# A change to a kernel

A Trainium2 kernel in Tile. Each change is traced through the code before it is run; then its result is given, and at the end why.

## The inputs

From the reference program:

~~~python
kernel_name = 'mk_gnn_resnorm_d1_gnn_r16_c835c6'
~~~

The reference program's inputs, by name, type and shape:

~~~text
x: float32 [6250, 256]
src: int32 [100000]
dst: int32 [100000]
edge_attr_32: float32 [100000, 32]
edge_type_3: int32 [100000]
L0_gnn_weights: float32 [3, 3, 256, 256]
L0_gnn_roots: float32 [3, 256, 256]
L0_gnn_biases: float32 [3, 256]
L0_gnn_edge_w: float32 [32, 256]
L0_gnn_edge_b: float32 [256]
~~~

## The kernel

This version passes the check below. Parts that the changes do not touch are left out, as marked.

~~~python
from contextlib import ExitStack
import concourse.bass as bass
import concourse.tile as tile
from concourse import mybir
from concourse.masks import make_identity
from concourse._compat import with_exitstack
F32 = mybir.dt.float32
BF = mybir.dt.bfloat16
I32 = mybir.dt.int32
AF = mybir.ActivationFunctionType
ALU = mybir.AluOpType
AX = mybir.AxisListType
# ... lines 13 to 20 left out
def general_path(
# ... lines 22 to 31 left out
    edge_w: bass.AP,
    edge_b: bass.AP,
    out: bass.AP,
):
    nc = tc.nc
    P = 128
    N, D = x.shape
    E, A = edge_attr.shape
    L, R = weights.shape[:2]
    NT = (N + P - 1) // P
    NP = NT * P
    K = R * NP
    HI = K // P
# ... lines 45 to 49 left out
    A1 = A + 1
    W = A + 3
# ... lines 52 to 54 left out
    const = ctx.enter_context(tc.tile_pool(name="const", bufs=1))
# ... lines 56 to 69 left out
    ident_b = const.tile([P, P], BF, name="ident_b")
# ... lines 71 to 80 left out
    before = const.tile([P, P], F32, name="before")
    nc.vector.tensor_scalar(before, rel, 0.0, None, op0=ALU.is_gt)
    after = const.tile([P, P], F32, name="after")
    nc.vector.tensor_scalar(after, rel, 0.0, None, op0=ALU.is_lt)
# ... lines 85 to 90 left out
    ew_sb = const.tile([A1, D], F32, name="ew_sb")
    nc.scalar.dma_start(ew_sb[:A, :], edge_w)
    nc.scalar.dma_start(ew_sb[A:A1, :], edge_b[None, :])
# ... lines 94 to 103 left out
    GA = 8
    with tc.tile_pool(name="keys", bufs=1) as keys, tc.tile_pool(name="hot", bufs=3) as hot, \
            tc.tile_pool(name="hist", bufs=1, space=PSUM) as hist_p:
# ... lines 107 to 111 left out
        for c0 in range(0, width, 2048):
            c1 = min(width, c0 + 2048)
            zeroed.append(nc.sync.dma_start(flat[:, c0:c1], zero[:, :c1 - c0]))
# ... lines 115 to 131 left out
        lo = keys.tile([EP, ET], BF, name="lo")
        nc.vector.tensor_copy(lo, lo_i)
        hi = keys.tile([EP, ET], BF, name="hi")
# ... lines 135 to 141 left out
        iota_b = keys.tile([P, HI if HI > P else P], BF, name="iota_b")
        nc.gpsimd.iota(iota_b, pattern=[[1, iota_b.shape[1]]], base=0, channel_multiplier=0,
                       allow_small_or_imprecise_dtypes=True)
        before_b = keys.tile([P, P], BF, name="before_b")
        nc.vector.tensor_copy(before_b, before)
        def one_hots(t0, g):
            oh_lo = hot.tile([EP, GA, P], BF, name="oh_lo")
            nc.vector.tensor_tensor(oh_lo[:, :g], iota_b[:EP, None, :P].to_broadcast([EP, g, P]),
                                    lo[:, t0:t0 + g, None].to_broadcast([EP, g, P]), op=ALU.is_equal)
            oh_hi = hot.tile([EP, GA, HI], BF, name="oh_hi")
            nc.vector.tensor_tensor(oh_hi[:, :g], iota_b[:EP, None, :HI].to_broadcast([EP, g, HI]),
                                    hi[:, t0:t0 + g, None].to_broadcast([EP, g, HI]), op=ALU.is_equal)
# ... lines 154 to 171 left out
        while step < HI:
# ... lines 173 to 176 left out
        nc.tensor.matmul(first_p, before, count, start=True, stop=False)
        nc.tensor.matmul(first_p, ones, cur, start=False, stop=True)
        first = keys.tile([P, HI], F32, name="first")
        nc.vector.tensor_copy(first, first_p)
        used_p = hist_p.tile([P, HI], F32, name="used_p")
        nc.tensor.matmul(used_p, ident, first, start=True, stop=False, skip_group_check=True)
# ... lines 183 to 185 left out
        with tc.tile_pool(name="rank", bufs=3) as rank, \
                tc.tile_pool(name="rank_p", bufs=2, space=PSUM) as rank_p:
            for t0 in range(0, ET, GA):
                g = min(GA, ET - t0)
                rec = rank.tile([EP, GA, W], F32, name="rec", bufs=4)
                nc.sync.dma_start(rec[:, :g, :A],
                                  edge_attr.rearrange("(p t) a -> p t a", p=EP)[:, t0:t0 + g, :])
                nc.scalar.activation(rec[:, :g, A:], meta[:, t0:t0 + g, :], AF.Copy)
                oh_lo, oh_hi = one_hots(t0, g)
                for h0 in range(0, g, 4):
                    h = min(4, g - h0)
                    row_p = rank_p.tile([P, 4, P], F32, name="row_p")
                    for i in range(h):
                        c = t0 + h0 + i
                        nc.tensor.matmul(row_p[:, i, :EP], lo[:, c:c + 1].to_broadcast([EP, P]),
# ... lines 201 to 204 left out
                    same = rank.tile([EP, 4, P], BF, name="same")
                    nc.vector.tensor_tensor(
                        same[:, :h, :EP], row_p[:EP, :h, :EP],
                        lo[:, t0 + h0:t0 + h0 + h, None].to_broadcast([EP, h, EP]), op=ALU.is_equal)
                    nc.vector.tensor_mul(same[:, :h, :EP], same[:, :h, :EP],
                                         before_b[:EP, None, :EP].to_broadcast([EP, h, EP]))
                    for i0 in range(0, h, 2):
                        n = min(2, h - i0)
                        at_p = rank_p.tile([EP, 2, HI], F32, name="at_p")
                        for i in range(i0, i0 + n):
# ... lines 215 to 217 left out
                            nc.tensor.matmul(used_p, oh_lo[:, j, :], oh_hi[:, j, :], start=False,
                                             stop=(t0 + j == ET - 1), skip_group_check=True)
# ... lines 220 to 228 left out
                for i in range(g):
# ... lines 230 to 234 left out
                    puts.append(put)
    with tc.tile_pool(name="prep1", bufs=1) as prep1, tc.tile_pool(name="prep", bufs=3) as prep, \
            tc.tile_pool(name="prep_p", bufs=2, space=PSUM) as prep_p:
# ... lines 238 to 270 left out
        done = prep1.tile([P, 1], F32, name="done")
        nc.vector.tensor_scalar(done, row_f, 0.0, None, op0=ALU.is_gt)
        for c0 in range(0, T, 200):
            c1 = min(T, c0 + 200)
            to_p = prep_p.tile([P, 200, 2], F32, name="to_p")
            for t0 in range(c0, c1, 4):
                h = min(4, c1 - t0)
                oh = prep.tile([P, 4, P], F32, name="oh_seg")
                nc.vector.tensor_tensor(oh[:, :h], iota_f[:, None, :].to_broadcast([P, h, P]),
                                        seg[:, t0:t0 + h, None].to_broadcast([P, h, P]), op=ALU.is_equal)
# ... lines 281 to 288 left out
            nc.vector.tensor_scalar(row_i[:, c0:c1], row_s[:, :c1 - c0], done, nowhere,
# ... lines 290 to 292 left out
    edge = ctx.enter_context(tc.tile_pool(name="edge", bufs=3))
# ... lines 294 to 297 left out
    def edge_phase(l, x_rows, readers):
        with tc.tile_pool(name=f"edge_p{l}", bufs=3, space=PSUM) as edge_p:
            last, puts = None, []
            for t0 in range(0, T, 2):
                if t0 % GA == 0:
                    g = min(GA, T - t0)
                    at = edge.tile([A1, GA, P], F32, name="at", bufs=2)
                    nc.sync.dma_start(at[:, :g, :].rearrange("a g p -> a (g p)"),
                                      attr_t[:, t0 * P:(t0 + g) * P])
                xs = edge.tile([P, 2, D], F32, name="xs", bufs=2)
                ew_p = edge_p.tile([P, 2, D], F32, name="ew_p")
                for i in range(2):
# ... lines 310 to 313 left out
                    nc.tensor.matmul(ew_p[:, i, :], at[:, t % GA, :], ew_sb, start=True, stop=True)
                oh = edge.tile([P, 2, P], F32, name="oh")
                nc.vector.tensor_tensor(oh, iota_f[:, None, :].to_broadcast([P, 2, P]),
                                        seg[:, t0:t0 + 2, None].to_broadcast([P, 2, P]), op=ALU.is_equal)
# ... lines 318 to 322 left out
                for i in range(2):
                    if last is None:
# ... lines 325 to 331 left out
                for i in range(2):
# ... lines 333 to 338 left out
                    puts.append(put)
# ... lines 340 to 345 left out
    def node_phase(l, w_sb, x_in, x_out, puts):
        loads = []
        rows = sums.rearrange("(r c p) d -> c p r d", r=R, p=P)
        with tc.tile_pool(name=f"node_p{l}", bufs=2, space=PSUM) as node_p:
            for c in range(NT):
                n = P if c < NT - 1 else NLAST
                h = node.tile([P, R, D], F32, name="h", bufs=2)
                loads.append(nc.sync.dma_start(h, rows[c]))
                after_all(loads[-1], puts)
                hs = node.tile([P, R, D], F32, name="hs")
                nc.vector.tensor_mul(hs, h, inv[:, c::NT, None].to_broadcast([P, R, D]))
# ... lines 357 to 370 left out
                if x_out is not None:
# ... lines 372 to 380 left out
                nc.scalar.activation(std, mv[:, 1:2], AF.Sqrt, bias=eps)
# ... lines 382 to 393 left out
def ordered_path(ctx, tc, x, attr_laid, A, weights, roots, biases, edge_w, edge_b, out, src, src_i, seg, place_i, consts, x_root,
                 first_rows, nodes, meta, flag, keep, filled, ready_ats):
    nc = tc.nc
    P = 128
    N, D = x.shape
    E = src.shape[0]
    L, R = weights.shape[:2]
# ... lines 401 to 403 left out
    U = T // 2
    assert OCT * A == P
# ... lines 406 to 413 left out
    order, _, _, least, most = schedule(N, E, 1, 0)
    reach = []
    for u, (lo, hi) in enumerate(zip(least, most)):
        if u < order[0]:
            reach.append((ASIDE + lo, ASIDE + hi))
        elif lo // RING == hi // RING:
            reach.append((lo % RING, hi % RING))
        else:
            reach.append((0, RING - 1))
# ... lines 423 to 426 left out
    oh_all = [dram.tile([P, 4 * WK], BF, name=f"oh_all{q}") for q in range(-(-U // 2))]
# ... lines 428 to 430 left out
    early_pool = only.enter_context(tc.tile_pool(name="first", bufs=1, side="right"))
    ew_sb, bias, seed = staged(x_root)
    blank = early_pool.tile([P, D + 2], F32, name="blank")
# ... lines 434 to 436 left out
    zero, eps, full_ones = filled
    def zero_acc(n0, n1):
        nc.scalar.activation(acc[:, :, :, n0:n1], zero[:, :, None, None].to_broadcast([P, DC + 1, R, n1 - n0]), AF.Copy)
# ... lines 440 to 443 left out
    def zero_rows():
        for rows_of in x_mid:
            nc.sync.dma_start(rows_of[N - P:N, :], x_all[:, NT - 1, :])
    src_r = big.tile(list(src_i.shape), I32, name="src_r")
# ... lines 448 to 450 left out
    edge = ctx.enter_context(tc.tile_pool(name="edge", bufs=2))
# ... lines 452 to 456 left out
    r_pool = ctx.enter_context(tc.tile_pool(name="r_p", bufs=1, space=PSUM))
    def load_x(c0):
        n = min(6, NT - 1 - c0)
        if n > 0:
            nc.scalar.dma_start(x_all[:, c0:c0 + n, :], x[c0 * P:(c0 + n) * P, :].rearrange("(c p) d -> p c d", p=P))
        if c0 + 6 >= NT - 1:
            last = N - (NT - 1) * P
            nc.scalar.dma_start(x_all[:last, NT - 1, :], x[N - last:, :])
    def load_root(l):
        r_sb = wpool.tile([P, DC, D], F32, name="r_sb")
        nc.sync.dma_start(r_sb, roots[l].rearrange("(c p) e -> p c e", p=P))
        b_sb = wpool.tile([P, D], F32, name="b_sb")
        nc.sync.dma_start(b_sb, biases[l:l + 1, :].to_broadcast([P, D]))
        return r_sb, b_sb
    def load_at(g):
        if g in ready_ats:
            return ready_ats.pop(g)
        at = early_pool.tile([P, GROUP // 2, P], F32, name="at", bufs=2)
# ... lines 475 to 483 stand in the diff
    class_f = early_pool.tile([P, zt], F32, name="class_f")
    rank = early_pool.tile([P, zt], BF, name="rank")
    aside = early_pool.tile([P, 3 * SETTLE], F32, name="aside")
    slot_f = early_pool.tile([P, 3 * SETTLE], F32, name="slot_f")
    over_f = early_pool.tile([P, 3 * SETTLE], F32, name="over_f")
    iota_c = early_pool.tile([P, classes], BF, name="iota_c")
    before = early_pool.tile([P, P], BF, name="before")
    total = early_pool.tile([P, 4, classes], BF, name="total")
    hots, seats = {}, {}
    taken_by = schedule(N, E, 1, 0)[1]
    sort_at = [SORT_AT + 1]
    while len(sort_at) <= -(-zt // 3):
        sort_at.append(min(p for p in range(sort_at[-1] + SORT_EVERY, U)
                           if not any(s <= p <= s + 4 for s in taken_by)))
    it_is = [0]
    def sort_begin():
        mine = src_i[:, :zt]
        nc.gpsimd.iota(iota_c, pattern=[[1, classes]], base=0, channel_multiplier=0, allow_small_or_imprecise_dtypes=True)
# ... lines 502 to 512 left out
    def sort_clear(j, n):
        t0, t1 = classes * j // n, classes * (j + 1) // n
        nc.sync.dma_start(table[t0 * P:t1 * P, :].rearrange("(t p) w -> p t w", p=P)[FILLED:],
                          blank[FILLED:, None, :].to_broadcast([P - FILLED, t1 - t0, D + 2]))
# ... lines 517 to 520 left out
    def sort_hot(g):
        hots[g] = early_pool.tile([P, 3, classes], BF, name="sort_hot")
        nc.vector.tensor_copy(total[:, 0], total[:, 3])
        for i, t in enumerate(tiles_in(g)):
            nc.vector.tensor_scalar(hots[g][:, i], iota_c, class_f[:, t:t + 1], None, op0=ALU.is_equal)
            nc.vector.tensor_add(total[:, i + 1], total[:, i], hots[g][:, i])
    def sort_count(g):
# ... lines 528 to 531 left out
        nc.tensor.matmul(flat, full_ones, total[:, :n].rearrange("p t w -> p (t w)"), start=False, stop=True)
# ... lines 533 to 545 left out
    def sort_end():
        most_p = o_pool.tile([P, 2, D], F32, name="o_p")
        crowd = early_pool.tile([P, 3], F32, name="crowd")
        nc.vector.tensor_reduce(crowd[:, 0:1], rank, AX.X, ALU.max)
        nc.tensor.transpose(most_p[:1, 0, :P], crowd[:, 0:1], ident)
        nc.tensor.matmul(most_p[:1, 1, :classes], full_ones[:, 0:1], total[:, len(tiles_in(-(-zt // 3) - 1))],
# ... lines 552 to 567 left out
        if it in sort_at[:-1]:
# ... lines 569 to 573 left out
    def find_rows(k):
        mine = src_i[:, 2 * order[0]:2 * (order[0] + EARLY)]
        to, of, here, back = ((src_r, src_i, N - P, N), (src_e, mine, N - 2 * P, N - P))[k // 4]
# ... lines 577 to 583 left out
    def load_came():
        e = 2 * P * order[0]
        nc.sync.dma_start(came_i.rearrange("p t e -> p (t e)"),
                          src[e:e + 2 * EARLY * P][None, :].to_broadcast([P, 2 * EARLY * P]))
# ... lines 588 to 600 left out
    def open_late():
# ... lines 602 to 604 left out
        ident_b = late_pool.tile([P, P], BF, name="ident_b")
        nc.vector.tensor_copy(ident_b, ident)
    def layer(l, r_sb, b_sb, ats, early, ready, pools):
        h_pool = pools.enter_context(tc.tile_pool(name="h_p", bufs=2, space=PSUM))
        ew_pool = pools.enter_context(tc.tile_pool(name="ew_p", bufs=OCT // 2, space=PSUM))
        share = 2 if l > 0 else 1
        order, starts, moved, _, _ = schedule(N, E, share, l)
        steps = len(order)
        fetched = [u for u in order if u < ZU]
        nth = {u: g for g, u in enumerate(fetched)}
# ... lines 615 to 622 left out
        xs, ew_ps, ohs, h_ps, h_ss, o_ps, rs = {}, {}, {}, {}, {}, {}, {}
        x0s, mvs, oh_bs, t_ss, places = {}, {}, {}, {}, []
        r_next, ats_next, early_next = (None, None), {}, {}
        at_qs, wide = {}, {}
        seen, h_bank, hot, waiting, summed = [0], {}, {}, [], {}
        (ew_ss, oh_ls, zone), ready_next = ready, ({}, {}, {})
        def first_of(p, n):
            return p == 0 or order[p - 1] // n != order[p] // n
        def opens(u):
            p = order.index(u)
            return p == 0 or span_of[order[p - 1]] != span_of[u]
        def closes(u):
            p = order.index(u)
            return p == steps - 1 or span_of[order[p + 1]] != span_of[u]
        def gather(u):
            if u >= ZU:
                return
            p = order.index(u)
            if p < (EARLY if l else FIRST):
                xs[u // 2] = early[u // 2]
            else:
                if first_of(p, 2):
# ... lines 645 to 666 left out
        def pairs_of(q):
            return range((tiles_of(q) + 1) // 2)
        def tiles_of(q):
            return lots[q - ZU // 2][2] if 2 * q >= ZU else 2 * min(2, U - 2 * q)
        def rows_of(u, i):
            return xs[u // 2][:, u % 2, i, :]
        def load_ew(q, into=None):
# ... lines 674 to 683 left out
            n = len(pairs_of(q))
            into = ew_ss if into is None else into
            into[q] = late_pool.tile([P, 2, 2, D], F32, name="ew_s", bufs=3)
            nc.sync.dma_start(into[q][:, :n].rearrange("p k i d -> p (k i d)"), ew_all[q][:, :n * 2 * D])
        def load_oh(q, into=None):
# ... lines 689 to 691 left out
            into = oh_ls if into is None else into
            into[q] = late_pool.tile([P, 4, WK], BF, name="oh_l", bufs=3)
            nc.sync.dma_start(into[q][:, :n].rearrange("p t w -> p (t w)"), oh_all[q][:, :n * WK])
        def keep_ew(q):
            n = len(pairs_of(q))
            if 2 * q < Z:
                there = early_pool.tile([P, 2, 2, D + 2], F32, name="keep", bufs=KEEP)
                nc.scalar.activation(there[:, :, :, :D], ew_ps[q], AF.Copy)
# ... lines 700 to 702 left out
            ew_s = early_pool.tile([P, 2, 2, D + 2], F32, name="keep", bufs=KEEP).rearrange("p k i w -> p (k i w)")
            ew_s = ew_s[:, :4 * D].rearrange("p (k i d) -> p k i d", k=2, i=2)
            nc.scalar.activation(ew_s[:, :n], ew_ps[q][:, :n], AF.Copy)
            nc.sync.dma_start(ew_all[q][:, :n * 2 * D], ew_s[:, :n].rearrange("p k i d -> p (k i d)"))
        def seed_ew(q):
            n = len(pairs_of(q))
            ew_ps[q] = ew_pool.tile([P, 2, 2, D], F32, name="ew_p")
            if 2 * q >= ZU:
                row_in = zone[q].bitcast(BF).rearrange("p k i w -> p (k i) w")
                for i in range(tiles_of(q)):
                    nc.tensor.matmul(ew_ps[q][:, 0].rearrange("p i d -> p (i d)")[:, i * P:(i + 1) * P],
                                     row_in[:, i, 2 * D + 3:2 * D + 4].to_broadcast([P, P]), ident_b,
                                     start=(i == 0), stop=(i == tiles_of(q) - 1), skip_group_check=True)
                return
            if l > 0:
                nc.scalar.activation(ew_ps[q][:, :n], ew_ss[q][:, :n], AF.Copy)
                return
            if len(ew_ps) > OCT // 2:
                nc.scalar.activation(ew_ps[q][:, :n], seed[:, None, None, :].to_broadcast([P, n, 2, D]), AF.Copy)
        def choose(q):
            n = tiles_of(q)
            hot[q] = late_pool.tile([P, 4, P], F32, name="hot", bufs=2)
            nc.vector.tensor_scalar(hot[q][:, :n].rearrange("p i e -> p (i e)"),
                                    ew_ps[q][:, 0].rearrange("p i d -> p (i d)")[:, :n * P],
                                    node_i[:, 0:1], None, op0=ALU.is_equal)
        def expand(q):
            _, b, n = lots[q - ZU // 2]
# ... lines 730 to 748 stand in the diff
                early_next[u // 2] = room(rooms)[:, :, :, :D]
            gather_pair(nc, early_next[u // 2], x_mid[l][:N, :], src_e, u, order[0], hold=hold_early)
        def complete(q):
            for k in pairs_of(q):
                rest = (r_pool if k else o_pool).tile([P, 2, D], F32, name="r_p" if k else "o_p")
                for i in range(2):
                    nc.tensor.matmul(rest[:, i, :], came[:, 4 * q + 2 * k + i - 2 * order[0], :], x_all[:, 1, :],
                                     start=True, stop=True)
                nc.vector.tensor_add(xs[q][:, k], rest, xs[q][:, k])
        def weigh(q, pairs=None):
            pairs = pairs_of(q) if pairs is None else pairs
            n = 1 if tiles_of(q) == 1 else 2
            there = xs[q][:, pairs.start:pairs.stop, :n]
            nc.vector.tensor_mul(there, ew_ps[q][:, pairs.start:pairs.stop, :n], there)
            nc.scalar.activation(there, there, AF.Relu)
        def weigh_last(q, k):
            for i in range(2):
                there = xs[q][:, k, i, :]
                nc.vector.tensor_mul(there, ew_ps[q][:, k, i, :], there)
                nc.scalar.activation(there, there, AF.Relu)
        def one_hot(q):
# ... lines 770 to 775 left out
            for i in reversed(range(n)):
                at = zone[q][:, i // 2, i % 2, D:D + 1] if q in zone else seg[:, 4 * q + i:4 * q + i + 1]
                nc.vector.tensor_scalar(hots_of[:, i, :].rearrange("p (a b) -> p a b", a=4), iota_w[:, :, :P // 4], at, None,
                                        op0=ALU.is_equal)
            if l == 0:
                oh_bs[q] = early_pool.tile([P, 4, WK], BF, name="oh_b", bufs=3)
# ... lines 782 to 786 left out
        def reduce(u):
# ... lines 788 to 790 left out
            first = opens(u) and part == 0
            if first:
# ... lines 793 to 797 left out
            if turned(span, last):
                for i in range(n):
                    t = u % 2 * 2 + i
                    if l == 0 and u // 2 in wide:
                        summed[u, i] = nc.tensor.matmul(h_p[:w, :D + 1], ohs[u // 2][:, t, :], wide[u // 2][:, u % 2, i, :],
                                         start=(i == 0 and first), stop=(i == n - 1 and closes(u)), skip_group_check=True)
                        continue
                    summed[u, i] = nc.tensor.matmul(h_p[:w, :D], ohs[u // 2][:, t, :], rows_of(u, i),
                                     start=(i == 0 and first), stop=(i == n - 1 and closes(u)), skip_group_check=True)
                    if l == 0:
                        summed[u, i] = nc.tensor.matmul(h_p[:w, D:D + 1], oh_bs[u // 2][:, t, :], full_ones[:, 0:1],
                                         start=False, stop=(i == n - 1 and closes(u)), skip_group_check=True)
                return
            for i in range(n):
                for d in range(CH):
                    summed[u, i] = nc.tensor.matmul(h_p[:, d * w:(d + 1) * w],
                                     rows_of(u, i)[:, d * P:(d + 1) * P] if d < DC else full_ones,
                                     (ohs if d < DC else oh_bs)[u // 2][:, u % 2 * 2 + i, :],
                                     start=(i == 0 and d == 0 and first), stop=(i == n - 1 and closes(u)), skip_group_check=True)
# ... lines 817 to 821 left out
        def turn(span):
# ... lines 823 to 825 left out
            if l == 0:
                nc.tensor.matmul(h_ps[span][:, DC * WK:(DC + 1) * WK], h_ss[span][:WK, D:D + 1].to_broadcast([WK, P]),
                                 ident[:WK, :WK], start=True, stop=True)
        def add(span):
# ... lines 830 to 835 left out
            if u < Z:
                _, alone = nc.values_load_multi_w_load_instructions(
                    place_i[0:1, u:u + 1], engines=[mybir.EngineType.DVE], min_val=0,
                    max_val=ASIDE + 2 * P - 1, skip_runtime_bounds_check_because="it is a place in acc")
                at_place = alone[0]
            else:
                if places[:1] != [u // 8]:
                    u0 = u // 8 * 8
                    _, loaded = nc.values_load_multi_w_load_instructions(
                        place_i[0:1, u0:min(u0 + 8, U)], engines=[mybir.EngineType.DVE], min_val=0,
                        max_val=ASIDE + 2 * P - 1, skip_runtime_bounds_check_because="it is a place in acc")
                    places[:] = [u // 8, *loaded]
                at_place = places[1 + u % 8]
            place = nc.s_assert_within(at_place, *reach[u],
                                       skip_runtime_bounds_check_because="it is a place in acc")
# ... lines 851 to 862 left out
        def root_keep(c):
            nc.vector.tensor_add(x_root[:, at_root[c], :], rs[c][:, 1, :], b_sb)
        def parts_of(c):
            return ((0,), (1, 2)) if c != 1 else ((0,), (1,), (2,))
        def node_mul(c, part):
# ... lines 868 to 871 left out
            for j, r in enumerate(parts_of(c)[part]):
# ... lines 873 to 885 left out
        def clear(slot):
            nc.scalar.activation(acc[:, :CH, :, slot:slot + P],
                                 zero[:, :, None, None].to_broadcast([P, CH, R, P]), AF.Copy)
            if slot == 0:
                nc.scalar.activation(acc[:, :CH, :, RING:ASIDE], zero[:, :, None, None].to_broadcast([P, CH, R, WIN]),
                                     AF.Copy)
        def node_end(c, part):
# ... lines 893 to 897 left out
            root = x_root[:n, at_root[c], :]
            for j, r in enumerate(parts_of(c)[part]):
# ... lines 900 to 911 left out
        def deviate(c):
            n = min(P, N - c * P)
            nc.scalar.activation(mvs[c][:n, 2:3], mvs[c][:n, 1:2], AF.Sqrt, bias=eps[:n])
        def norm(c):
# ... lines 916 to 919 left out
            nc.scalar.activation(x_all[:n, c, :], x_all[:n, c, :], AF.Identity, bias=mv[:n, 0:1], scale=mv[:n, 1:2])
# ... lines 921 to 927 left out
        node_at = {s: c for c, s in enumerate(starts)}
# ... lines 929 to 932 left out
        at_root = {c: (j + 2 * FIRST) % roots_in for j, c in enumerate(turns_of)}
        root_at = {}
        for j, c in enumerate(turns_of):
            step = max(3 + int((steps - 110) * (1 - (1 - j / NT) ** 0.5)), max(root_at, default=-1) + 6)
            if j >= roots_in:
                step = max(step, starts[turns_of[j - roots_in]] + 5)
            assert step + 8 <= starts[c]
            root_at[step] = c
        if l > 0:
            for p, u in enumerate(order):
                if u >= ZU:
                    _, b, n = lots[u // 2 - ZU // 2]
                    assert all(p - WEIGH - 1 < starts[c] for c in range(b, b + n)), (u, p)
        x_at = {(5 * c - 16 if c else -4): c for c in range(0, NT - 1, 6)}
        given_at = {}
        if l == L - 1:
            used = {c: s + 1 for s, c in root_at.items()}
            used[1] = max(used[1], EARLY + 1)
            for p, u in enumerate(order):
                if u >= ZU:
                    _, b, n = lots[u // 2 - ZU // 2]
                    used.update((c, max(used[c], p - WEIGH)) for c in range(b, b + n))
            for c in turns_of:
# ... lines 956 to 961 stand in the diff
                return order[it + k] if 0 <= it + k < steps else None
            if l < L - 1 and 0 <= it + soon - steps < EARLY:
                gather_early(it + soon - steps)
            if l == 0:
                find_step(it)
            if l > 0 and pair(LOAD_OH) is not None and first_of(it + LOAD_OH, 2) and pair(LOAD_OH) < ZU:
# ... lines 968 to 975 stand in the diff
                zero_rows()
            if l == 0 and it in zero_at:
                zero_acc(*zero_at[it])
            if l == 0:
                sort_step(it)
            if l == 0 and it in x_at:
                load_x(x_at[it])
            if it == 10:
                nc.sync.dma_start(w_sb, weights[l].rearrange("r (c p) e -> p (r c) e", p=P))
            if l == L - 1 and it + 3 in given_at:
                load_x0(given_at[it + 3])
            if l == L - 1 and it in given_at:
                c = given_at[it]
                nc.vector.tensor_add(x_all[:, c, :], x_all[:, c, :], x0s[c])
            if l < L - 1 and it == max(max(root_at) + 8, steps - 40):
                r_next = load_root(l + 1)
            if pair(0) is not None:
                reduce(pair(0))
            if l < L - 1 and it == steps:
                if l == 0:
                    open_late()
                for q in dict.fromkeys(u // 2 for u in order_of(N, E, l + 1)[:2 * READY]):
                    load_ew(q, ready_next[0])
                    load_oh(q, ready_next[1])
            if pair(AHEAD) is not None:
# ... lines 1001 to 1009 stand in the diff
                turn(span)
            if it - 6 in root_at:
                root_keep(root_at[it - 6])
            if it == moved:
                move()
            if it - 2 == moved:
                clear(P)
            if it in next_at:
                node_end(next_at[it], 0)
            if it in over_at:
                node_end(over_at[it], 1)
                if over_at[it] == 1:
                    node_end(1, 2)
                clear(slot_of(over_at[it]))
            if it + 1 in node_at and slot_of(node_at[it + 1]) == 0:
                wrap()
            for span in add_at.get(it, ()):
                add(span)
            if pair(WEIGH) is not None and first_of(it + WEIGH, 2):
                if pair(WEIGH) // 2 != order[-1] // 2:
                    weigh(pair(WEIGH) // 2)
            if pair(WEIGH) is not None and pair(WEIGH) // 2 == order[-1] // 2:
                k = pair(WEIGH) % 2
                if pair(WEIGH) == order[-1]:
                    weigh_last(pair(WEIGH) // 2, k)
                else:
                    weigh(pair(WEIGH) // 2, range(k, k + 1))
            if l > 0 and it + WEIGH + 2 < EARLY and pair(WEIGH + 2) is not None and first_of(it + WEIGH + 2, 2):
# ... lines 1038 to 1045 stand in the diff
                root_turn(root_at[it])
            if it - 2 in root_at:
                root_turned(root_at[it - 2])
            if it - 3 in root_at:
                root_mul(root_at[it - 3])
            if it in node_at:
                node_mul(node_at[it], 0)
            if it in next_at:
                node_mul(next_at[it], 1)
                if next_at[it] == 1:
                    node_mul(1, 2)
            if it - 1 in over_at and l == L - 1:
                deviate(over_at[it - 1])
            if it - 3 in over_at and l == L - 1:
                norm(over_at[it - 3])
            if pair(2) is not None and first_of(it + 2, 2) and pair(2) // 2 != order[-1] // 2:
                one_hot(pair(2) // 2)
            if pair(3) is not None and first_of(it + 3, 2) and pair(3) // 2 == order[-1] // 2:
                one_hot(pair(3) // 2)
# ... lines 1065 to 1075 left out
ROOTS = 21
GROUP = 8
ROWS = 8
OCT = 4
PARTS = 3
# ... lines 1081 to 1095 left out
ZONE_AT = 114
ZONE_SPACE = 7.1
# ... lines 1098 to 1106 left out
WEIGH = 2
ASTRAY = 1024
def zone_of(N, E):
    P = 128
    U = -(-E // (2 * P))
    node = lambda e: N * min(1.0, e / E) ** 2
    v = 2
    while v < U and node(2 * P * (v + 2)) * (1 + 6 / (2 * P * (v + 2)) ** 0.5) + 2 <= P:
# ... lines 1115 to 1117 left out
    P = 128
    return -(-int(E * (P / N) ** 0.5 + ASTRAY / 2) // (4 * P)) * 2
def first_pairs(N, E):
    P = 128
    return int((E * (2 * P / N) ** 0.5 - ASTRAY / 2) / (4 * P)) * 2
def first_zone(N, E):
    return -(-E // (2 * 128 * GROUP)) * GROUP
# ... lines 1125 to 1127 left out
def zone_pairs(N, E):
    ZU = first_zone(N, E)
    return [(ZU + 2 * j, ZU + 2 * j + (n + 1) // 2) for j, (_, _, n) in enumerate(lots_of(N))]
def places_of(N, E):
    K = first_pairs(N, E)
    quads = [K + ZONE_AT + int(ZONE_SPACE * j) for j in range(zone_of(N, E) // 2)]
    lots = [K + LOT_AT + int(LOT_SPACE * j + LOT_MORE * j * j) for j in range(len(lots_of(N)))]
    return [w + w % 2 for w in quads], [w + w % 2 for w in lots], K + MIDDLE_AT
def spans_of(N, E):
    P = 128
    U = -(-E // (2 * P))
    K = first_pairs(N, E)
    Z = zone_of(N, E)
    last = last_pairs(N, E)
    quads, lots, middle = places_of(N, E)
    stops = {K, last, last + 5, middle, *quads, *lots}
    node = lambda e: N * min(1.0, e / E) ** 2
    spans, u = [(v, v + 2) for v in range(0, Z, 2)], Z
    while u < U:
        v = u + 1
        while v < U and v not in stops:
# ... lines 1149 to 1152 left out
        spans.append((u, v))
# ... lines 1154 to 1160 left out
def order_of(N, E, l):
    U = -(-E // 256)
    K = first_pairs(N, E)
# ... lines 1164 to 1166 left out
    order = list(range(K, U)) + list(range(K - 1, last - 1, -1))
    where = lambda w: order.index(min(u for u in opening if u >= w))
    quads, lots, middle = places_of(N, E)
    if l == 0:
        for w, u in zip(quads, range(0, Z, 2)):
            at = where(w)
            order[at:at] = (u, u + 1)
    else:
        for w, (u, v) in zip(lots, zone_pairs(N, E)):
            at = where(w)
            order[at:at] = range(u, v)
    at = where(middle)
    order[at:at] = range(last - 1, Z - 1, -1)
    return order
def stages(N, E, share, l):
    order = order_of(N, E, l)
    last = last_pairs(N, E)
    at = {u: p for p, u in enumerate(order)}
    spans = sorted(spans_in(N, E, l), key=lambda s: min(at[s[0]], at[s[1] - 1]))
    opens = [min(at[u], at[v - 1]) for u, v in spans]
    closes = [max(at[u], at[v - 1]) for u, v in spans]
    taken, turns, added, banks = {}, {}, {}, {}
    groups, n = [], 0
    while n < len(spans):
        m = n + 1
        while m < min(n + share, len(spans)) and closes[m] - closes[m - 1] <= 4:
            m += 1
        groups.append(range(n, m))
        n = m
    for k, group in enumerate(groups):
        done = closes[group[-1]]
        late = k + 2 < len(groups)
        some = any(turned(spans[n], last) for n in group)
        by = min(opens[groups[k + 2][0]] - 1, done + (4 if some else 3)) if late else 0
        if spans[group[-1]][1] == -(-E // 256):
            by = 0
        by = max(by, done + 1 + some)
        for j, n in enumerate(group):
# ... lines 1205 to 1207 left out
            if turned(s, last):
                turns[s] = max(done + 1, by - 1)
                taken[s] = max(done + 1, turns[s] - 1)
            elif late and j < len(group) - 1:
                added[s] = max(done + 1, by - 1)
# ... lines 1213 to 1215 left out
def schedule(N, E, share, l):
    P = 128
    U = -(-E // (2 * P))
    NT = -(-N // P)
    K = first_pairs(N, E)
    last = last_pairs(N, E)
    spans = spans_in(N, E, l)
    order = order_of(N, E, l)
    added = {s: p + 1 for s, p in stages(N, E, share, l)[2].items()}
    done = []
    for c in range(NT):
        edges = E * min(1.0, (P * (c + 1) / N) ** 0.5)
        u = U if c == NT - 1 else min(U, -(-int(edges) // (2 * P)) + 4)
        done.append(max(added[s] for s in spans if K <= s[0] < U and (s[0] < u or s[0] == K)))
# ... lines 1230 to 1234 left out
    moved = done[1] + 1
# ... lines 1236 to 1238 left out
    for c in range(2, NT):
        if starts[0] is None and ready <= max(done[c] + 2, step + 4):
            step = starts[0] = max(ready, step + 4)
        apart = 2 if c > NT - QUICK and step == starts[c - 1] else 4
        step = starts[c] = max(done[c] + paces(c, NT), step + apart)
    if starts[0] is None:
        step = starts[0] = max(ready, step + 4)
    starts[1] = max(max(added.values()), step + 4)
    for s in spans:
        u, p = s[0], added[s]
        if u >= U:
            assert p <= starts[0]
        elif u >= K:
            assert all(p <= starts[c] or least[u] >= P * (c + 1) for c in range(2, NT))
            assert p <= moved or least[u] >= 2 * P
            assert all(p < starts[c] or least[u] >= P * c for c in range(8, NT, 8))
            for b in range(RING // P + 1, (most[u] + WIN - 1) // P + 1):
                assert (moved + 2 if b - RING // P == 1 else starts[b - RING // P] + 4) < p
        else:
            assert most[u] <= 2 * P and p <= starts[1] and (p <= starts[0] or u >= last)
    return order, starts, moved, least, most
def room(rooms):
    rooms.append(rooms.pop(0))
    return rooms[-1]
def staged(x_root):
# ... lines 1264 to 1270 stand in the diff
        t = 2 * (u - u0) + i
        got = nc.gpsimd.indirect_dma_start(
            out=xs[:, u % 2, i, :], out_offset=None, in_=x_rows[:, :],
            in_offset=bass.IndirectOffsetOnAxis(ap=src_i[:, t:t + 1], axis=0))
        if hold:
            hold(got, u, i)
        if after:
            after()
@with_exitstack
def kernel_body(ctx, tc, x, src, dst, edge_attr, edge_type, weights, roots, biases, edge_w,
                            edge_b, attr_laid, src_laid, dst_laid, type_laid, out):
    nc = tc.nc
    P = 128
    N, D = x.shape
    E = src.shape[0]
    NT = (N + P - 1) // P
    TC = src_laid.shape[1]
    T = (E + P - 1) // P
    T -= T % -2
    U = T // 2
    assert 3 * WIN <= P
    K = schedule(N, E, 1, 0)[0][0]
    keep = ctx.enter_context(tc.tile_pool(name="keep", bufs=1))
# ... lines 1294 to 1298 left out
    for name, width, value, kind in (("zero_o", 1, 0.0, F32), ("eps", 1, EPS, F32), ("full_ones", P, 1.0, BF)):
        filled.append(keep.tile([P, width], kind, name=name))
# ... lines 1301 to 1309 left out
    place_i = keep.tile([1, U], I32, name="place_i")
    flag = keep.tile([1, 1], I32, name="flag")
    meta = keep.tile([P, 2 * zone_of(N, E), 2], F32, name="meta")
    next_i = keep.tile([P, 1], F32, name="next_i")
    nc.vector.tensor_scalar(next_i, node_i, float(P), None, op0=ALU.add)
    x_root = keep.tile([P, ROOTS, D], F32, name="x_root")
    with tc.tile_pool(name="look", bufs=1) as look, tc.tile_pool(name="look_p", bufs=2, space=PSUM) as look_p, \
            tc.manual_schedule():
        nc.sync.dma_start(src_f, src_laid[:, 2 * K:2 * (K + FIRST)])
        nc.sync.dma_start(src_i, src_laid)
        dst_raw = look.tile([P, TC], I32, name="dst_raw")
        nc.scalar.dma_start(dst_raw, dst_laid)
        typ_raw = look.tile([P, TC], I32, name="typ_raw")
        nc.sync.dma_start(typ_raw, type_laid)
        ready_ats = {}
        for j in range(2):
            there = x_root[:, 2 * FIRST + 2 * j:2 * FIRST + 2 * j + 2, :].rearrange("p i (h e) -> p (i h) e", e=P)
            nc.sync.dma_start(there.rearrange("p q e -> p (q e)"), attr_laid[K // GROUP + j])
            ready_ats[K // GROUP + j] = there
# ... lines 1329 to 1337 stand in the diff
        ends = look.tile([P, 4], F32, name="ends")
        nc.vector.memset(ends, 0.0)
        base_i = look.tile([1, U + 1], I32, name="base_i")
        nc.vector.memset(base_i, 0)
        nc.vector.tensor_scalar(limits, limits, 0.0, float(E), op0=ALU.max, op1=ALU.min)
        nc.vector.scalar_tensor_tensor(limits, limits, N / E ** 2, limits, op0=ALU.mult, op1=ALU.mult)
        first_rows = {}
        for u in schedule(N, E, 1, 0)[0][:FIRST]:
            if u // 2 not in first_rows:
                j = 4 * len(first_rows)
                first_rows[u // 2] = x_root[:, j:j + 4, :].rearrange("p (k i) d -> p k i d", k=2)
            gather_pair(nc, first_rows[u // 2], x, src_f, u, K)
        dst_t = look.tile([P, TC], F32, name="dst_t")
        nc.vector.tensor_copy(dst_t, dst_raw)
        base = look.tile([1, U], F32, name="base")
        nc.vector.tensor_scalar(base, dst_t[0:1, 0:2 * U:2], float(N - 1), 0.0, op0=ALU.min, op1=ALU.max)
        base_g = look.tile([1, U], F32, name="base_g")
        nc.vector.tensor_copy(base_g, base)
        Z, last = zone_of(N, E), last_pairs(N, E)
# ... lines 1357 to 1361 left out
        for u, v in spans_of(N, E)[Z // 2:]:
            if runs and runs[-1][1] == v - u:
                runs[-1][2] += 1
            else:
                runs.append([u, v - u, 1])
        for u, n, k in runs:
            if n > 1:
                there = base_g[:, u:u + n * k].rearrange("p (k n) -> p k n", n=n)
                first = base[:, u:u + n * k].rearrange("p (k n) -> p k n", n=n)[:, :, 0:1]
                nc.vector.tensor_copy(there[:, :, 1:], first.to_broadcast([1, k, n - 1]))
# ... lines 1372 to 1378 left out
        nc.vector.tensor_tensor(off[:, :2 * U].rearrange("p (u i) -> p u i", i=2),
                                dst_t[:, :2 * U].rearrange("p (u i) -> p u i", i=2),
                                base_p[:, :U, None].to_broadcast([P, U, 2]), op=ALU.subtract)
        tiles, rest = divmod(E, P)
# ... lines 1383 to 1395 left out
            nc.vector.scalar_tensor_tensor(beyond, tail, float(1 - nodes), beyond, op0=ALU.add, op1=ALU.max)
        beyond_p = look_p.tile([1, P], F32, name="beyond_p", bufs=1)
        nc.tensor.transpose(beyond_p, beyond, ident)
        worst = look.tile([1, 1], F32, name="worst")
        nc.vector.tensor_reduce(worst, beyond_p, AX.X, ALU.max)
        nc.vector.tensor_tensor(worst, worst, astray, op=ALU.max)
        nc.vector.tensor_scalar(flag, worst, 0.0, None, op0=ALU.is_gt)
        left = look.tile([P, D], F32, name="left")
        is_row = look.tile([P, PARTS], F32, name="is_row")
        part = look.tile([P, D], BF, name="part")
        rows_of = look.tile([P, D], F32, name="rows_of")
        for k in range(PARTS):
            rest_of = left if k else seed
            nc.vector.tensor_scalar(is_row[:, k:k + 1], node_i, float(k), None, op0=ALU.is_equal)
            nc.vector.tensor_copy(part, rest_of)
            if k < PARTS - 1:
                nc.vector.tensor_sub(left, rest_of, part)
            if k:
# ... lines 1414 to 1420 stand in the diff
        nc.vector.tensor_copy(base_i[:, :U], base_g)
        ring_i = look.tile([1, U + 1], I32, name="ring_i")
        nc.vector.tensor_scalar(ring_i, base_i, RING - 1, None, op0=ALU.bitwise_and)
        ring = look.tile([1, U + 1], F32, name="ring")
        nc.vector.tensor_copy(ring, ring_i)
        nc.vector.tensor_scalar(ring[:, :K], base_g[:, :K], float(ASIDE), None, op0=ALU.add)
        nc.vector.tensor_copy(place_i, ring[:, :U])
        nc.vector.scalar_tensor_tensor(seg[:, :2 * U], typ_t[:, :2 * U], float(WIN), off[:, :2 * U],
                                       op0=ALU.mult, op1=ALU.add)
    unordered = nc.values_load(flag[0:1, 0:1], min_val=0, max_val=1)
    with tc.If(unordered == 0):
        ordered_path(tc, x, attr_laid, edge_attr.shape[1], weights, roots, biases, edge_w, edge_b, out, src, src_i, seg, place_i,
                     (ident, ones, iota_w), x_root, first_rows, (node_i, next_i), meta, flag, keep, filled, ready_ats)
    again = nc.values_load(flag[0:1, 0:1], min_val=0, max_val=1)
    with tc.If(again > 0):
        general_path(tc, x, src, dst, edge_attr, edge_type, weights, roots, biases, edge_w, edge_b, out)
_INS = ['x', 'src', 'dst', 'edge_attr_32', 'edge_type_3', 'L0_gnn_weights', 'L0_gnn_roots',
        'L0_gnn_biases', 'L0_gnn_edge_w', 'L0_gnn_edge_b']
def laid_out(inputs):
    import numpy as _np
    P = 128
    attr = _np.asarray(inputs["edge_attr_32"])
    E, A = attr.shape
    U = -(-E // (2 * P))
# ... lines 1445 to 1451 stand in the diff
        a[:E] = inputs[name]
        out[name + "_laid"] = _np.ascontiguousarray(a.reshape(2 * U, P).T)
    return out
def kernel(**inputs):
    import numpy as _np
    import concourse.bacc as _bacc
    import concourse.tile as _tile
    from concourse import mybir as _mybir
    from concourse.bass_utils import run_bass_kernel_spmd as _run
    nc = _bacc.Bacc("TRN2", target_bir_lowering=False, num_devices=1, dynamic_dma_scratch_size=2048)
    arrays, args = {}, []
    for name in _INS:
        a = _np.ascontiguousarray(inputs[name])
        arrays[f"in_{name}_dram"] = a
        args.append(nc.dram_tensor(f"in_{name}_dram", a.shape, _mybir.dt.from_np(a.dtype),
                                   kind="ExternalInput").ap())
    for name, a in laid_out(inputs).items():
        arrays[f"in_{name}_dram"] = a
        args.append(nc.dram_tensor(f"in_{name}_dram", a.shape, _mybir.dt.from_np(a.dtype),
                                   kind="ExternalInput").ap())
    shape = tuple(inputs["x"].shape)
    args.append(nc.dram_tensor("out_0_dram", shape, _mybir.dt.float32, kind="ExternalOutput").ap())
# ... lines 1474 to 1477 left out
~~~

## The check

Each version is built for the chip and then run in the instruction-level simulator with its race detector on. The run must end, and the outputs must be finite and agree with the reference within bounds. A version can fail by a data race, a semaphore race, a deadlock, NaN or inf, wrong values, a read of memory that it has not written, or a refusal by the build. The simulator fills memory that was never written with NaN and refuses most reads of bytes that still belong to an earlier tile. Tile gives a tile its slot at its first write; tiles of one tag take their slots in the order in which the code first writes them, while other ready work may be reordered; a deadlock over slots is found when the kernel is built.

## Change 1, to the kernel above

~~~diff
--- before.py
+++ after.py
@@ -475,9 +475,9 @@
         nc.sync.dma_start(at.rearrange("p q e -> p (q e)"), attr_laid[g])
         return at
     def load_one_at(q):
-        at = early_pool.tile([P, P], F32, name="at_q", bufs=2)
-        j = q % (GROUP // 2)
-        nc.sync.dma_start(at, attr_laid[2 * q // GROUP][:, j * P:(j + 1) * P])
+        at = early_pool.tile([P, 2, P], F32, name="at_q", bufs=3)
+        j, rows = q // 2 % (GROUP // 4), slice(q % 2 * 2 * A, (q % 2 + 1) * 2 * A)
+        nc.sync.dma_start(at[rows].rearrange("p i e -> p (i e)"), attr_laid[2 * q // GROUP][rows, 2 * j * P:2 * (j + 1) * P])
         return at
     zt = 2 * Z
     slot_i = early_pool.tile([P, zt], I32, name="slot_i")
@@ -730,19 +730,21 @@
             for i in range(n):
                 nc.tensor.matmul(ew_ps[q][:, i // 2, i % 2, :], hot[q][:, i, :], x_all[:, b + i, :],
                                  start=(i % 2 == 0), stop=(i % 2 == 1 or i == n - 1), skip_group_check=True)
-        def make_ew(q):
-            n = len(pairs_of(q))
-            at = at_qs[q] if 2 * q < order[0] else ats[2 * q // GROUP][:, q % (GROUP // 2), :]
-            done = seen[0]
-            seen[0] += n
-            for k in range(max(0, min(n, OCT - done))):
-                nc.tensor.matmul(ew_ps[q][:, k].rearrange("p i d -> p (i d)"), full_ones[:PARTS, :],
-                                 bias.rearrange("p i d -> p (i d)"), start=True, stop=False)
-            for k in range(n):
-                half = slice(k * 2 * A, (k + 1) * 2 * A)
-                nc.tensor.matmul(ew_ps[q][:, k].rearrange("p i d -> p (i d)"), at[half, :],
-                                 ew_sb[half].rearrange("p i d -> p (i d)"), start=False, stop=True,
-                                 skip_group_check=done + k >= OCT)
+        def make_ew(quads):
+            for q in quads:
+                n, done = len(pairs_of(q)), seen[0]
+                seen[0] += n
+                for k in range(max(0, min(n, OCT - done))):
+                    nc.tensor.matmul(ew_ps[q][:, k].rearrange("p i d -> p (i d)"), full_ones,
+                                     bias.rearrange("p i d -> p (i d)"), start=True, stop=True)
+            for i in range(2):
+                for q in quads:
+                    j = q // 2 % (GROUP // 4)
+                    at = at_qs[q][:, i, :] if 2 * q < order[0] else ats[2 * q // GROUP][:, 2 * j + i, :]
+                    for k in pairs_of(q):
+                        rows = slice((q % 2 * 2 + k) * A, (q % 2 * 2 + k + 1) * A)
+                        nc.tensor.matmul(ew_ps[q][:, k, i, :], at[rows, :], ew_sb[rows, 0, :], start=False, stop=True,
+                                         skip_group_check=True)
         def gather_early(p):
             u = order[p]
             if first_of(p, 2):
@@ -956,6 +958,20 @@
                 step = max(used[c], max(given_at, default=0) + 2)
                 assert step <= starts[c] + 2, (c, step, starts[c])
                 given_at[step] = c
+        where = {}
+        for p, u in enumerate(order):
+            where.setdefault(u // 2, p)
+        quads, make_at, seed_at, j = list(where), {}, {}, 0
+        while j < len(quads):
+            both = quads[j:j + 2]
+            if l > 0 or len(both) < 2 or both[0] % 2 == both[1] % 2 or j and where[both[0]] - where[quads[j - 1]] < 2:
+                both = both[:1]
+            p = where[both[0]]
+            if l == 0:
+                make_at[p - WEIGH - 3 + len(both)] = both
+            for k, q in enumerate(both):
+                seed_at.setdefault(p - WEIGH - 3 + k, []).append(q)
+            j += len(both)
         for it in range(-11, max(starts) + 8):
             it_is[0] = it
             def pair(k):
@@ -968,8 +984,8 @@
                 load_oh(pair(LOAD_OH) // 2)
             if l > 0 and pair(LOAD_EW) is not None and first_of(it + LOAD_EW, 2):
                 load_ew(pair(LOAD_EW) // 2)
-            if l == 0 and pair(7) is not None and pair(7) < order[0] and first_of(it + 7, 2):
-                at_qs[pair(7) // 2] = load_one_at(pair(7) // 2)
+            if l == 0 and pair(8) is not None and pair(8) < order[0] and first_of(it + 8, 2):
+                at_qs[pair(8) // 2] = load_one_at(pair(8) // 2)
             if l == 0 and pair(AHEAD) is not None and pair(AHEAD) >= order[0] and pair(AHEAD) // GROUP not in ats:
                 ats[pair(AHEAD) // GROUP] = load_at(pair(AHEAD) // GROUP)
             if l == 0 and it == 17:
@@ -1001,9 +1017,8 @@
                 gather(pair(AHEAD))
             for span in take_at.get(it, ()):
                 take(span)
-            if pair(WEIGH + 2) is not None and first_of(it + WEIGH + 2, 2):
-                if l == 0:
-                    make_ew(pair(WEIGH + 2) // 2)
+            if it in make_at:
+                make_ew(make_at[it])
             if pair(WEIGH + 1) is not None and first_of(it + WEIGH + 1, 2) and pair(WEIGH + 1) >= ZU:
                 expand(pair(WEIGH + 1) // 2)
             for span in turn_at.get(it, ()):
@@ -1038,8 +1053,8 @@
                 complete(pair(WEIGH + 2) // 2)
             if l == 0 and pair(WEIGH + 1) is not None and first_of(it + WEIGH + 1, 2):
                 keep_ew(pair(WEIGH + 1) // 2)
-            if pair(WEIGH + 3) is not None and first_of(it + WEIGH + 3, 2):
-                seed_ew(pair(WEIGH + 3) // 2)
+            for q in seed_at.get(it, ()):
+                seed_ew(q)
             if pair(WEIGH + 2) is not None and first_of(it + WEIGH + 2, 2) and pair(WEIGH + 2) >= ZU:
                 choose(pair(WEIGH + 2) // 2)
             if it in root_at:
@@ -1264,7 +1279,7 @@
     D = x_root.shape[2]
     first = ROOTS - STAGED
     return (x_root[:, first:first + 2, :],
-            x_root.bitcast(BF)[:PARTS, first + 2, :].rearrange("p (i d) -> p i d", i=2),
+            x_root.bitcast(BF)[:, first + 2, :].rearrange("p (i d) -> p i d", i=2),
             x_root[:, first + 3, :])
 def gather_pair(nc, xs, x_rows, src_i, u, u0=0, after=None, hold=None):
     for i in range(2):
@@ -1329,9 +1344,8 @@
         ew_sb, bias, seed = staged(x_root)
         A = edge_w.shape[0]
         nc.scalar.dma_start(seed, edge_b[None, :].to_broadcast([P, D]))
-        nc.vector.memset(ew_sb, 0.0)
         for j in range(OCT):
-            nc.scalar.dma_start(ew_sb[j * A:(j + 1) * A, j % 2, :], edge_w)
+            nc.scalar.dma_start(ew_sb[j * A:(j + 1) * A, 0, :], edge_w)
         limits = look.tile([1, 2, U], F32, name="limits")
         nc.gpsimd.iota(limits, pattern=[[2 * ASTRAY, 2], [2 * P, U]], base=-ASTRAY, channel_multiplier=0,
                        allow_small_or_imprecise_dtypes=True)
@@ -1414,7 +1428,7 @@
                 nc.vector.scalar_tensor_tensor(rows_of, part, is_row[:, k:k + 1], rows_of, op0=ALU.mult, op1=ALU.add)
             else:
                 nc.vector.tensor_scalar(rows_of, part, is_row[:, k:k + 1], None, op0=ALU.mult)
-        nc.vector.tensor_copy(bias, rows_of[:PARTS, None, :].to_broadcast([PARTS, 2, D]))
+        nc.vector.tensor_copy(bias, rows_of[:, None, :].to_broadcast([P, 2, D]))
         nc.vector.tensor_copy(meta[:, :, 0], dst_t[:, :2 * Z])
         typ_t = look.tile([P, TC], F32, name="typ_t")
         nc.vector.tensor_copy(typ_t, typ_raw)
@@ -1445,7 +1459,7 @@
     G = -(-U // GROUP)
     rows = _np.zeros((G * GROUP * 2 * P, A), attr.dtype)
     rows[:E] = attr
-    laid = rows.reshape(G, GROUP // 2, 2, 2, P, A).transpose(0, 2, 3, 5, 1, 4)
+    laid = rows.reshape(G, GROUP // 4, 2, 2, 2, P, A).transpose(0, 2, 3, 6, 1, 4, 5)
     out = {"attr_laid": _np.ascontiguousarray(laid).reshape(G, OCT * A, GROUP // 2 * P)}
     for name, pad in (("src", 0), ("dst", 0), ("edge_type_3", 1000)):
         a = _np.full(U * 2 * P, pad, _np.asarray(inputs[name]).dtype)
~~~

### Trace

1. The hunks, in order.
- `load_one_at`: `at_q` grows from [P, P], bufs=2, to [P, 2, P], bufs=3; only 64 rows are loaded, chosen by `q % 2`.
- `make_ew` takes a list of quads; the bias matmul contracts over 128 rows; the edge matmuls contract over A rows each and write `ew_ps[q][:, k, i, :]`, with `i` outermost.
- New tables `where`, `make_at`, `seed_at`.
- `at_q` loads move from `pair(7)` to `pair(8)`.
- `make_ew` and `seed_ew` are called from the tables.
- `staged`: `bias` spans all partitions.
- The `ew_sb` memset goes; `edge_w` lands in column 0 of all four row blocks.
- The `bias` copy covers P partitions.
- `laid_out`: new transpose.

2. Numbers. `OCT * A == P` with OCT = 4 gives A = 32. GROUP = 8, WEIGH = 2. `ready_ats` views 2 rows of D as `(i h)` columns of P and receives `GROUP // 2 * P` = 512 elements, so D = 256. `ew_p` [P, 2, 2, D] fp32 is 4 KiB: two banks, one per `k`; `bufs=OCT // 2` = 2 slots, four banks.

3. Does the layout match the reads? Dimensions are (g, j, q%2, k, i, P, A); the transpose gives (g, q%2, k, A, j, i, P). The row is `(q%2*2+k)*32 + a`, the column `(2j+i)*128 + p`. `make_ew` uses `rows = slice((q % 2 * 2 + k) * A, ...)` and `[:, 2 * j + i, :]`, which agree. `load_one_at` with q = 3: j = 1, rows 64:128, columns 256:512; reads are rows 64:96 and 96:128. With q = 0: rows 0:64, columns 0:256. Every row read was loaded.

4. `ew_sb`: `ew_sb[rows, 0, :]` is written for j = 0..3 over rows 0:128 by the four DMAs. Column 1 is now unwritten, and the printed lines read only column 0. The removed memset ordered only those DMAs. Stationary and moving operands start on the same partition (0, 32, 64, 96), as a tile position needs.

5. `bias`: at k = 0 `tensor_scalar(rows_of, part, is_row[:, k:k + 1], ...)` writes all 128 partitions; `is_row` is 0 from partition 3 upward and `part` is finite, so those rows are zero. `full_ones` [128, 128] against `bias` [128, 512] gives the same sum in one bank, both bf16. The bf16 view of row `first + 2` holds 512 elements. Correct.

6. Accumulation flags. The bias matmul has `start=True` over a whole bank on 128 partitions, setting all its bits; the edge matmuls use `start=False` and add into columns 0:256 and 256:512. `seen` counts pairs, so the first two quads cover the four banks. Later quads are seeded by `activation(ew_ps[q][:, :n], seed...)` when `len(ew_ps) > OCT // 2`, and the bits remain set because no `start=True` reaches those banks at l = 0. `stop=True` on the bias group is matched by `skip_group_check=True` on every follower.

7. Schedule at l = 0. For a pair at position p, with the second quad at p + 2: seeds at p − 5 and p − 4, make at p − 3. For a single: seed p − 5, make p − 4, as before. In the loop `make_ew` precedes `seed_ew`, so both seeds come from earlier iterations than the make. For l > 0 `both` is one quad, seeded at p − 5, which equals the old `pair(WEIGH + 3)`.

8. Do two `ew_p` slots suffice? Pairs (a, b) at p, p + 2 and (c, d) at p + 4, p + 6. `keep_ew(a)` runs at p − 3 after the make, `weigh(a)` at p − 2, `keep_ew(b)` at p − 1, `weigh(b)` at p. Seed c at p − 1 takes a's slot, whose last reader was at p − 2. Seed d at p + 0 takes b's slot; `weigh` stands above `seed_ew` in the loop body, so b is released first. After a one-pair quad the guard `where[both[0]] - where[quads[j - 1]] < 2` forces a single. When the first quad of a pair has one pair (b at p + 1, next at p + 3): seed at p − 2 follows `weigh(a)` in that iteration; the next second seed at p − 1 follows `weigh(b)` at p − 1. No cycle is found. Whether a quad is split into two separate places in `order` depends on lines left out.

9. `at_q` timing. A second quad at p + 2 loads at p − 6, ahead of the make at p − 3; the first loads at p − 8. The next quad loads at p − 4 while both are live: three tiles, and bufs=3. The fourth loads at p − 2, after the make. `ats[...]` loads at `pair(AHEAD)`, ahead of `make_ew` in the body; a pair has opposite parities, and a second quad in a new group needs AHEAD ≥ 5, whose value is left out. SBUF growth is 3 × 1024 − 2 × 512 = 2 KiB a partition; the total cannot be formed.

10. Do row tiles share a bank? The Trainium skill, "PSUM — Partial Sum Buffer", states that different row tiles must not write one bank at once and that software has to order them. Two TensorE instructions get only queue order under Tile. Issue order for a pair (a even, b odd): i = 0 gives a/k0 rows 0:32, a/k1 rows 32:64, b/k0 rows 64:96, b/k1 rows 96:128, in four different banks; i = 1 repeats the same row tile into the same bank. Within one quad each bank meets only one edge row tile.

11. The bias matmul is a full 128-row matmul into the bank that a 32-row tile writes next. In the first make the order is bias a0, a1, b0, b1, then edge a0 rows 0:32, so a0's two writers overlap in rows and lie three matmuls apart. Each 32-row tile shares array rows with the full-row bias matmul, so they are not disjoint row tiles running side by side; this is what the widening from `[:PARTS]` removes. The Trainium skill, "TensorE: Matmul & The Clock Gate", states that matmuls start and end in program order. If the first quad were made alone, bias k0, bias k1, edge k0, edge k1 has the same shape.

12. Across slot reuse a bank can pass from row tile 0 to row tile 64 when parity changes. Between them stand `weigh`, `keep_ew` and the ScalarE seed in `seed_ew`, on which the new matmul waits by semaphore. That seed is the ordering.

13. `complete(q)` at p − 4 touches only `xs`, and `choose` applies only at `>= ZU`; neither depends on the moved make.

14. Weighing. Layout, written bytes, flags and slot counts close on printed lines. The possible faults, in the order they would be met: a missing `ats` entry if AHEAD is below 5, SBUF space, a slot cycle on an irregular stretch of `order`, and a bank conflict reported between the bias matmul and a row-tiled follower. None is certain. The riskiest new access is the 32-row matmul into `ew_ps[q][:, k, i, :]`, closed by `rows` depending on `q % 2` and `k` only, and by the bias matmul using all of `full_ones`. The forecast is a pass.

Verdict before the run: it passes the check (chance of passing: 62 in 100).

### Result

The version passed the check. It also gave the right result on a Trainium2 chip.

## Why change 1 passed

A near version deadlocked:

~~~text
DeadlockException: Deadlock detected!
Tile ew_p_11950 (needed by I-11951, InstActivation from kernel.py::721) is waiting for a slot of tag 'ew_p' (without tag= or offset=, a tile's tag is its name) of pool 'ew_p' (bufs=2); all of that tag's slots are held by ew_p_11836, ew_p_11912.
If the tiles on a line above must be live at the same time, raise bufs= for their tag or give some of them another tag.
  line 1488, in kernel: with _tile.TileContext(nc) as tc:
~~~

From that version to this one:

~~~diff
--- before.py
+++ after.py
@@ -737,5 +737,5 @@
                 for k in range(max(0, min(n, OCT - done))):
                     nc.tensor.matmul(ew_ps[q][:, k].rearrange("p i d -> p (i d)"), full_ones,
-                                     bias.rearrange("p i d -> p (i d)"), start=True, stop=False)
+                                     bias.rearrange("p i d -> p (i d)"), start=True, stop=True)
             for i in range(2):
                 for q in quads:
@@ -744,5 +744,5 @@
                     for k in pairs_of(q):
                         rows = slice((q % 2 * 2 + k) * A, (q % 2 * 2 + k + 1) * A)
-                        nc.tensor.matmul(ew_ps[q][:, k, i, :], at[rows, :], ew_sb[rows, 0, :], start=False, stop=(i == 1),
+                        nc.tensor.matmul(ew_ps[q][:, k, i, :], at[rows, :], ew_sb[rows, 0, :], start=False, stop=True,
                                          skip_group_check=True)
         def gather_early(p):
@@ -965,5 +965,5 @@
         while j < len(quads):
             both = quads[j:j + 2]
-            if l > 0 or len(both) < 2 or both[0] % 2 == both[1] % 2:
+            if l > 0 or len(both) < 2 or both[0] % 2 == both[1] % 2 or j and where[both[0]] - where[quads[j - 1]] < 2:
                 both = both[:1]
             p = where[both[0]]
~~~

The weakest place is the two slots of tag `ew_p` (`bufs=OCT // 2` = 2). For a pair whose first quad stands at position p, `seed_at` puts the second seed at p − 4, which for a second quad at p + 2 is one step earlier than the old schedule's p − 3. The pair's first quad then holds one slot. The other slot belongs to the preceding quad, at position r, until `weigh` reads it at r − 2.

`weigh` stands above `seed_ew` in the loop body, so the slot is freed in code order only if r − 2 ≤ p − 4, that is p − r ≥ 2. This rule comes from the code, and `where[both[0]] - where[quads[j - 1]] < 2` enforces it by making that quad a single.

The near version lacks the clause. The other two edits change only `stop=` flags, which no printed line ties to a slot. With r = p − 1, a third `ew_p` tile is first written at p − 4, while the freeing `weigh` comes at p − 3. The message fits: `ew_p_11950` is needed by `I-11951`, an `InstActivation`, which is the `seed[:, None, None, :]` copy in `seed_ew`. The holders `ew_p_11836` and `ew_p_11912` are likely the preceding quad and the pair's first quad. The message does not print what keeps that `weigh` behind the seed. The kernel before the change seeded one quad at a time, at p − 5.

The trace in hindsight. Step 8 decided it: it counted the slots and named the guard, though step 14 listed the slot cycle third among faults that were not certain and called another access riskiest. Step 13 is false in "touches only `xs`": `complete` also reads `came` and `x_all` and writes the PSUM tiles `o_p` and `r_p`; none is `ew_p`, so its conclusion holds. Step 4 leaves out that the removed memset also supplied the zeros that the old matmul over `ew_sb[half]` read in the other column; the new matmuls do not read those bytes. Steps 8 and 9 rested on left-out lines (`order`, AHEAD), step 5 on the left-out `node_i`. Step 11's reason for widening `[:PARTS]` is a guess, not run. The pass settles AHEAD, SBUF space and the slot cycle for these shapes. The simulator reported no bank conflict, and the chip run gave the right result.

To carry over. When a change moves the first write of a tile earlier in a hand-scheduled loop, write the condition "last reader of the slot's previous tile comes no later than this write" as an inequality on positions. Test it at the smallest gap that the order allows, not only at the regular spacing.
